# A change to a kernel

A Trainium2 kernel in raw Bass. Each change is traced through the code before it is run; then its result is given, and at the end why.

## The inputs

From the reference program:

~~~python
kernel_name = 'mk_xattn_ffn_d2_seqx_r4_8068d3'
~~~

The reference program's inputs, by name, type and shape:

~~~text
x: float32 [4, 512, 256]
ctx_1024: float32 [4, 512, 256]
mask_Bx1xSxS2_ik1: int32 [4, 1, 512, 512]
L0_xattn_wq: float32 [256, 256]
L0_xattn_bq: float32 [256]
L0_xattn_wk: float32 [256, 256]
L0_xattn_bk: float32 [256]
L0_xattn_wv: float32 [256, 256]
L0_xattn_bv: float32 [256]
L0_xattn_wo: float32 [256, 256]
L0_xattn_bo: float32 [256]
L0_xattn_pos_bias: float32 [512, 512]
L0_xattn_gamma: float32 [256]
L0_xattn_beta: float32 [256]
L0_xattn_w1: float32 [256, 1024]
L0_xattn_b1: float32 [1024]
L0_xattn_w2: float32 [1024, 256]
L0_xattn_b2: float32 [256]
L0_ffn_router_w: float32 [256, 64]
L0_ffn_router_b: float32 [64]
L0_ffn_w1: float32 [64, 256, 64]
L0_ffn_b1: float32 [64, 64]
L0_ffn_w2: float32 [64, 64, 256]
L0_ffn_b2: float32 [64, 256]
L0_ffn_sw1: float32 [2, 256, 512]
L0_ffn_sb1: float32 [2, 512]
L0_ffn_sw2: float32 [2, 512, 256]
L0_ffn_sb2: float32 [2, 256]
L1_xattn_Wq: float32 [256, 256]
L1_xattn_bq: float32 [256]
L1_xattn_Wk: float32 [256, 256]
L1_xattn_bk: float32 [256]
L1_xattn_Wv: float32 [256, 256]
L1_xattn_bv: float32 [256]
L1_xattn_Wo: float32 [256, 256]
L1_xattn_bo: float32 [256]
L1_ffn_w1: float32 [1024, 256]
L1_ffn_b1: float32 [1024]
L1_ffn_w2: float32 [256, 1024]
L1_ffn_b2: float32 [256]
~~~

## The kernel

This version passes the check below. Parts that the changes do not touch are left out, as marked.

~~~python
from contextlib import ExitStack, contextmanager
import concourse.bass as bass
from concourse import mybir
F32 = mybir.dt.float32
FR = mybir.dt.float32r
BF16 = mybir.dt.bfloat16
I32 = mybir.dt.int32
ALU = mybir.AluOpType
ACT = mybir.ActivationFunctionType
AX = mybir.AxisListType
ds = bass.ds
P = 128
B, T, D, H = 4, 512, 256, 1024
C = D // P
NT = B * T // P
TT = T // P
# ... lines 17 to 30 left out
        self.eng, self.sem, self.start, self.per, self.passed, self.k = eng, sem, start, per, passed, 0
    def inc(self, ins):
        self.k += 1
        ins.then_inc(self.sem, 1)
    def wait(self):
        self.eng.wait_ge(self.sem, self.start + self.k)
    def hold(self):
        self.wait()
        self.eng.sem_inc(self.passed, 1)
    def link(self, ins):
        self.inc(ins)
        self.wait()
    def end(self):
        assert self.k == self.per, (self.k, self.per)
def f(ap):
    return ap.bitcast(F32)
class Norm:
    def __init__(self, sb, sem, name):
        self.st6 = sb(name + "_st6", [P, TT, 6], F32)
        self.mv = sb(name + "_mv", [P, TT, 2], F32)
        self.var = sb(name + "_var", [P, TT], F32)
        self.rstd = sb(name + "_rstd", [P, TT], F32)
        self.stats = sem(name + "_stats")
        self.var_eps = sem(name + "_var_eps")
        self.root = sem(name + "_root")
        self.passed = sem("pool_passed")
def norm_stats(dve, nm, chain, src):
    for tt in range(TT):
        chain.inc(dve.bn_stats(nm.st6[:, tt, :], src(tt)))
    chain.hold()
    for tt in range(TT):
        dve.bn_aggr(nm.mv[:, tt, :], nm.st6[:, tt, :]).then_inc(nm.stats, 1)
def norm_pool(pool, nm, n, power):
    pool.wait_ge(nm.stats, n * TT + TT)
    pool.sem_inc(nm.passed, 1)
    pool.tensor_scalar(nm.var[:, :], nm.mv[:, :, 1], EPS, 0.0, ALU.add, ALU.add).then_inc(nm.var_eps, 1)
    pool.wait_ge(nm.var_eps, n + 1)
    pool.tensor_tensor(nm.rstd[:, :], nm.var[:, :], power[:, 0:TT], ALU.pow).then_inc(nm.root, 1)
def products(pe, out, lhs, rhs, chunks=C, passes=PASSES, start=True, stop=True, skip=False):
    n, m = 0, chunks * len(passes)
    for c in range(chunks):
        for a, b in passes:
            last = pe.matmul(out, lhs(a, c), rhs(b, c), start=start and n == 0, stop=stop and n == m - 1,
                             skip_group_check=skip)
            n += 1
    return last
RING = 4
# ... lines 78 to 83 stand in the diff
        self.groups, self.gated, self.skip, self.late = groups, gated, skip, late
        self.hid = [ps(f"{name}_hid{i}", [P, T], F32) for i in range(2)]
        self.y = [ps(f"{name}_y{i}", [P, 2 * D], F32) for i in range(2)]
        self.hs = sb(name + "_hs", [P, 2, T], F32)
        self.h = [sb(f"{name}_h{'hl'[i]}", [P, RING, T], FR) for i in range(2)]
        if gated:
            self.ms = sb(name + "_ms", [P, RING, T], F32)
            self.gate_used = sem(name + "_gated")
        self.hid_ready = sem(name + "_hid_ready")
        self.activated = sem(name + "_activated")
        self.hi_gated = sem(name + "_hi_gated")
        self.hi_plain = sem(name + "_hi_plain")
        self.split = sem(name + "_split")
        self.h_used = sem(name + "_h_used")
        self.y_used = sem(name + "_y_used")
    def tile(self, q, i, s, first=False):
        return Tile(q, i, s, self.skip * HT, first)
class Tile:
    def __init__(self, q, i, s, before, first):
        self.first = first
        self.q, self.i, self.t, self.n = q, i, s, q * B * HT + i * HT + s - before
        if s >= HT:
            self.i, self.t = i + 1, s - HT
def mlp_stream(eng, m, step, batch_end=None):
    for s in range(LAG):
        step(m.tile(0, m.skip, s, s == 0), m.tile(0, m.skip, s - 1) if s else None, None)
    def batch(q, i, peeled):
        def at(s):
            if not peeled or s < HT:
                return m.tile(q, i, s)
            return m.tile(q + 1, 0, s - HT, s == HT) if q + 1 < m.groups else None
        for s in range(LAG, HT + LAG):
            step(at(s), at(s - 1), at(s - LAG))
        if batch_end is not None:
            batch_end(q, i)
    for q in range(m.groups):
        last = B - 1 - (m.late if q == m.groups - 1 else 0)
        if q or m.skip < last:
            with eng.Fori(0 if q else m.skip, last) as i:
                batch(q, i, False)
        batch(q, last, True)
def mlp_pe(pe, m, weights, xt, new_group=None, p1=PASSES, p2=PASSES):
    pe.sem_inc(m.h_used, RING)
    def step(cur, _, back):
        if cur is not None:
            if new_group is not None and cur.first:
# ... lines 130 to 145 left out
def mlp_act(act, m, func, bias, scale=None):
    act.sem_inc(m.activated, 2)
    def step(cur, prev, _):
# ... lines 149 to 161 left out
def mlp_dve(dve, g, m, add_y):
# ... lines 163 to 174 left out
    def step(cur, prev, _):
# ... lines 176 to 204 left out
def split_dma(sp, s, dst, srcs):
    for j, src in enumerate(srcs):
        sp.dma_start(dst[:, j], src.rearrange("(c p) n -> p c n", p=P)).then_inc(s, 16)
def build(nc, a, out):
    with ExitStack() as whole:
        def maker(stack):
            def sb(name, shape, dt):
                return stack.enter_context(nc.sbuf_tensor(name, shape, dt))
            def ps(name, shape, dt):
                return stack.enter_context(nc.psum_tensor(name, shape, dt))
# ... lines 215 to 230 left out
        sb, _ = maker(whole)
        g.x_res = sb("x_res", [P, NT, D], F32)
        g.ident = sb("ident", [P, P], F32)
        g.power = sb("power", [P, TT], F32)
        g.cols = sb("cols", [P, sum(COLS.values())], F32)
        g.rows = sb("rows", [P, len(ROWS), D], F32)
        g.w_stage = sb("w_stage", [P, 2, 2 * H], F32)
        g.consts = sem("constants_loaded")
        g.w_staged = sem("w_stage_loaded")
        g.w_split = sem("w_split")
        g.col = lambda name, j=0: g.cols[:, col_at(name, j):col_at(name, j) + 1]
# ... lines 242 to 244 left out
        def group_buffers(stack, k):
            gsb, _ = maker(stack)
# ... lines 247 to 250 left out
        with ExitStack() as st:
# ... lines 252 to 254 left out
            with ExitStack() as st1:
                group_buffers(st1, 0)
                g.attn = maker(st1)[0]("attn", [P, NT, D], F32)
# ... lines 258 to 272 left out
def group_dma(sp, g, k, parts=range(PARTS)):
# ... lines 274 to 288 left out
def group_split(pool, g, k):
    pool.wait_ge(g.w_staged, 16 * PARTS * (k + 1))
    n = SPLITS * k
    for j, w in enumerate((g.W1, g.W2)):
# ... lines 293 to 304 left out
def early_phase(nc, g, sb, ps):
# ... lines 306 to 308 left out
    h_at = (nc.sbuf_base + 31) // 32 * 32
    h = [sb(f"f0_h{p}", [P, HR, T], FR) for p in "hl"]
    xh = sb("rt_xh", [P, TT, D], F32)
    xn_at = (nc.sbuf_base + 31) // 32 * 32
    xn = sb("rt_xn", [P, TT, D], F32)
    rws = sb("rt_rws", [P, C, P], F32)
    RW = [sb(f"rt_rw{p}", [P, C, P], FR) for p in "hl"]
    b2s = sb("rt_b2s", [P, D], F32)
    B2 = [sb(f"rt_b2{p}", [P, D], FR) for p in "hl"]
    sb2 = sb("rt_sb2", [P, D], F32)
    st6 = sb("rt_st6", [P, 4, TT, 6], F32)
    mv = sb("rt_mv", [P, 4, TT, 2], F32)
    var = sb("rt_var", [P, 4, TT], F32)
    rstd = sb("rt_rstd", [P, 4, TT], F32)
    neg = sb("rt_neg", [P, 2, TT], F32)
    shift = sb("rt_shift", [P, 2, TT], F32)
    top = sb("rt_top", [P, TT, K_TOP], F32)
    ntop = sb("rt_ntop", [P, TT], F32)
    tot = sb("rt_tot", [P, 2, TT], F32)
    pair_at = (nc.sbuf_base + 31) // 32 * 32
    lgT = sb("rt_lgT", [P, T], F32)
    cwTs = sb("rt_cwTs", [P, T], FR)
    cwx = sb("rt_cwx", [P, TT, GR, 2, EG], FR)
    cwo = sb("rt_cwo", [P, 2, 2, P], F32)
    lg = sb("rt_lg", [P, TT, E], F32)
    ex = sb("rt_ex", [P, TT, E], F32)
    left = b2s[:, :].rearrange("p (t e) -> p t e", t=TT)
    emb = sb("aft_emb", [P, TT, D], F32)
    km = sb("aft_km", [P, 3, C], F32)
    nbq = sb("aft_nbq", [P, C], F32)
    npm = sb("aft_npm", [P, TT], F32)
    gate = g.gate
    pos = nc.alloc_sbuf_tensor_at("aft_pos", [P, TT, T], F32, offset=h_at)
    sg = nc.alloc_sbuf_tensor_at("aft_sg", [P, C, T], F32, offset=xn_at)
    pair = nc.alloc_sbuf_tensor_at("aft_pair", [P, 2, C, T], F32, offset=pair_at)
    kT = [nc.alloc_sbuf_tensor_at(f"aft_kT{p}", [P, TT, D], FR, offset=g.gate_at + k * TT * D * 4)
          for k, p in enumerate("hl")]
    wst = pair[:, :, :, :].rearrange("p a c t -> p (a c t)").rearrange("p (w c n) -> p w c n", w=4, c=C)
    ek, ekv = pair[:, 0], pair[:, 1]
    W = [w[:, :, :].rearrange("p (w c) n -> p w c n", w=4) for w in g.W2[1]]
    ewT = [w[:, :, :].rearrange("p c (a n) -> p (c a) n", n=T) for w in g.W1[1]]
    HB = [ps(f"f0_hid{i}", [P, T], F32) for i in range(2)]
    YF = [ps(f"f0_y{i}", [P, 2 * D], F32) for i in range(2)]
    R = [ps(f"rt_r{i}", [P, T], F32) for i in range(4)]
    XB, YB = R[0:2], R[2:4]
    names = ("w", "wh", "wl", "sum", "beta", "hid", "act", "hi", "lo", "y", "yadd", "bn1", "mv1", "eps1", "root1", "sh1",
             "xh", "xg", "new", "bn2", "mv2", "eps2", "root2", "sh2", "xn", "sb2", "tx", "txh", "txl", "lg", "lgT", "lt",
# ... lines 356 to 362 stand in the diff
    af = {n: sem("aft_" + n) for n in names}
    s_pass = sem("dve_passed")
    s_gate = g.gate_loaded
    s_cw = [sem(f"fr_weights_stored{k}") for k in range(2)]
    def x_of(b):
        return g.x_res[:, b * TT:(b + 1) * TT, :]
    def attn_of(b):
        return g.attn[:, b * TT:(b + 1) * TT, :]
    def xT_of(b, q, c):
        return g.xT[q][:, c, b * T:(b + 1) * T]
    def embT(q, c):
        return xT_of(B - 1, q, c)
    def kT2(q, j):
        return kT[q][:, 2 * j:2 * j + 2, :]
    def weights_of(n):
        return group_weights(g, 0 if n < FIRST else 1)
    def v_banks(b):
        return HB if b < 2 else XB
    def q_banks(b):
        return YF if b < 2 else XB
    def key_banks(b):
        return XB if b else YB
    def halves(bank):
        return bank[:, :].rearrange("p (t d) -> p t d", d=D)
    with nc.Block() as block:
        @block.sync
        def _(sp):
            x, ctx = (a[n].rearrange("(t p) d -> p t d", p=P) for n in ("x", "ctx"))
            sp.dma_start(g.x_res[:, 0:TT, :], x[:, 0:TT]).then_inc(af["x"], 16)
# ... lines 392 to 401 stand in the diff
            group_dma(sp, g, 1)
            def gates(b, tiles_of_b=HT):
                sp.wait_ge(s_cw[b % 2], 32 * (b // 2 + 1))
                if b == 0:
                    sp.wait_ge(af["num"], 2 * B)
                for t in range(tiles_of_b):
                    n = b * HT + t
                    if n >= RING:
                        sp.wait_ge(s["mul"], n - RING + 1)
                    for x in range(2):
                        sp.dma_start(gate[HE * x:HE * x + HE, t % RING, :],
                                     g.cw[2 * t + x, b * T:(b + 1) * T].partition_broadcast(HE)).then_inc(s_gate[t % RING], 16)
            for b in range(B):
                if b >= B - EARLY:
                    gates(b - B + EARLY)
                if b == 1:
                    group_dma(sp, g, 2)
                sp.wait_ge(s["cwo"], b + 1)
                for x in range(2):
                    sp.dma_start(g.cw[:, b * T:(b + 1) * T].rearrange("e (j x p) -> e j x p", j=2, x=2)[:, :, x, :],
                                 cwo[E * x:E * x + E, b % 2, :, :]).then_inc(s_cw[b % 2], 16)
            gates(EARLY, AHEAD)
            for k in range(2):
                sp.wait_ge(s_cw[k], 16 * B)
        @block.gpsimd
        def _(pool):
            def root(b, k, bn, eps, rt, sh):
                pool.wait_ge(bn, TT * b + TT)
                pool.tensor_scalar(var[:, k, :], mv[:, k, :, 1], EPS, 0.0, ALU.add, ALU.add).then_inc(eps, 1)
                pool.tensor_scalar(neg[:, k, :], mv[:, k, :, 0], -1.0, 0.0, ALU.mult, ALU.add).then_inc(eps, 1)
                pool.wait_ge(eps, 2 * b + 2)
                pool.tensor_tensor(rstd[:, k, :], var[:, k, :], g.power[:, 0:TT], ALU.pow).then_inc(rt, 1)
                pool.wait_ge(rt, b + 1)
                pool.tensor_tensor(shift[:, k, :], neg[:, k, :], rstd[:, k, :], ALU.mult).then_inc(sh, 1)
            def aft_root(b, k, means, eps, done):
                pool.wait_ge(means, TT * b + TT)
                pool.tensor_scalar(var[:, k, :], mv[:, k, :, 1], EPS, 0.0, ALU.add, ALU.add).then_inc(eps, 1)
                pool.wait_ge(eps, b + 1)
                pool.tensor_tensor(rstd[:, k, :], var[:, k, :], g.power[:, 0:TT], ALU.pow).then_inc(done, 1)
            def root_emb(b):
                aft_root(b, 2, af["em"], af["ev"], af["er"])
            def root_z(b):
                aft_root(b, 3, af["zs"], af["zv"], af["zr"])
            def add_b2(b):
                pool.wait_ge(af["zn"], TT * b + TT)
                pool.tensor_tensor(attn_of(b), emb[:, :, :], tiles(g.row("b2_0"), TT), ALU.add).then_inc(af["zb"], 1)
            def add_beta(b):
                pool.wait_ge(af["ea"], TT * b + TT)
                for j in range(2):
                    part = g.x_res[:, b * TT + 2 * j:b * TT + 2 * j + 2, :]
                    pool.tensor_tensor(part, part, tiles(g.row("beta")), ALU.add).then_inc(s["beta"], 1)
            def add_sb2(b):
                pool.wait_ge(s["xn"], TT * b + TT)
                for j in range(2):
                    part = g.x_res[:, b * TT + 2 * j:b * TT + 2 * j + 2, :]
                    pool.tensor_tensor(part, part, tiles(sb2[:, :]), ALU.add).then_inc(s["sb2"], 1)
            def low_group1(j):
                w, at = (g.W1, g.W2)[j // 4], j % 4 * PIECE
                hi, lo = (w[1][q][:, :, :].rearrange("p a b -> p (a b)")[:, at:at + PIECE] for q in range(2))
# ... lines 461 to 466 stand in the diff
            pool.affine_select(out=pos[:, :, :], in_=pos[:, :, :], compare_op=ALU.is_ge, fill=0.0, base=BAND - 1,
                               pattern=[[-P, TT], [1, T]], channel_multiplier=-1).then_inc(af["band"], 1)
            pool.wait_ge(af["band"], 1)
# ... lines 470 to 475 stand in the diff
                if b:
                    pool.wait_ge(af["num"], 2 * b + 2)
                    for k in (2 * b - 2, 2 * b - 1):
                        add_beta(k)
                if b + 2 < B:
                    root_emb(b + 2)
                root_z(b)
                add_b2(b)
            pool.wait_ge(s["sum"], 1)
            for b in range(B):
                if b == 1:
                    for j in range(4):
                        low_group1(j)
                root(b, 0, s["mv1"], s["eps1"], s["root1"], s["sh1"])
                if b == 1:
                    for j in range(4, 8):
                        low_group1(j)
                if b == 0:
                    root_z(3)
                root(b, 1, s["mv2"], s["eps2"], s["root2"], s["sh2"])
                if b == 0:
                    add_b2(3)
                add_sb2(b)
            pool.wait_ge(s["y"], FIRST)
            group_split(pool, g, 2)
        @block.scalar
        def _(act):
            def relu(n):
                act.wait_ge(s["hid"], n + 1)
                if n >= 2:
                    act.wait_ge(s["lo"], n - 1)
                func, bias = (ACT.Relu, "b1_0") if n < FIRST else (ACT.Silu, "eb1")
                act.activation(hs[:, n % 2, :], HB[n % 2][:, :], func, bias=g.col(bias, n % HT)).then_inc(s["act"], 1)
            def high(n):
                act.wait_ge(s["act"], n + 1)
                if n >= FIRST:
                    act.wait_ge(s["mul"], n - FIRST + 1)
                if n >= HR:
                    act.wait_ge(s["y"], n - HR + 1)
                act.activation(h[0][:, n % HR, :], hs[:, n % 2, :], ACT.Copy).then_inc(s["hi"], 1)
            def emb_high(b):
                for c in range(C):
                    act.wait_ge(af["ett"], C * b + c + 1)
                    act.activation(embT(0, c), XB[c][:, :], ACT.Copy).then_inc(af["eth"], 1)
            def exp_k(b):
                act.wait_ge(af["nb"], b + 1)
# ... lines 522 to 526 left out
            def exp_q(b):
                if b:
                    act.wait_ge(af["y"], 2 * b)
                for c in range(C):
                    act.wait_ge(af["q"], 2 * b + c + 1)
                    act.activation(sg[:, c, :], q_banks(b)[c][:, :], ACT.Exp, bias=nbq[:, c:c + 1], scale=-1.0)\
                       .then_inc(af["e"], 1)
# ... lines 534 to 539 left out
            def ekv_high(b):
                act.wait_ge(af["den"], 2 * b + 2)
                for j in range(2):
                    act.wait_ge(af["ekvT"], 2 * b + j + 1)
                    act.activation(kT2(0, j), halves(YB[j]), ACT.Copy).then_inc(af["ekvTh"], 1)
            def y_high(b):
                for c in range(C):
                    act.wait_ge(af["y"], 2 * b + c + 1)
                    act.activation(xT_of(b, 0, c), ekv[:, c, :], ACT.Copy).then_inc(af["yh"], 1)
            def z_high(b):
                for c in range(C):
                    act.wait_ge(af["zt"], C * b + c + 1)
                    act.activation(xT_of(b, 0, c), YB[c][:, :], ACT.Copy).then_inc(af["zth"], 1)
            def high_group1(j):
                w, at = (g.W1, g.W2)[j // 4], j % 4 * PIECE
                act.activation(w[1][0][:, :, :].rearrange("p a b -> p (a b)")[:, at:at + PIECE],
                               g.w_stage[:, j // 4, at:at + PIECE], ACT.Copy).then_inc(s["g1h"], 1)
            def centre(b, k, src, dst, ready, was, uses, done):
                act.wait_ge(ready, b + 1)
                if b:
                    act.wait_ge(was, uses * b)
                for tt in range(TT):
                    act.activation(dst[:, tt, :], src[:, tt, :], ACT.Identity, bias=shift[:, k, tt:tt + 1],
                                   scale=rstd[:, k, tt:tt + 1]).then_inc(done, 1)
            def centre_xn(b):
                centre(b, 1, x_of(b), xn, s["sh2"], s["tx"], C, s["xn"])
            def turn_high(b):
                for c in range(C):
                    act.wait_ge(s["tx"], C * b + c + 1)
                    act.activation(xT_of(b, 0, c), XB[c][:, :], ACT.Copy).then_inc(s["txh"], 1)
            def logits(b):
                act.wait_ge(s["lg"], b + 1)
                if b:
                    act.wait_ge(s["lt"], b)
                act.activation(lgT[:, :], R[0][:, :], ACT.Identity, bias=g.col("rb")).then_inc(s["lgT"], 1)
            def exponentials(b):
                act.wait_ge(s["ntop"], b + 1)
                if b:
                    act.wait_ge(s["ct"], b)
                for tt in range(TT):
                    act.activation(ex[:, tt, :], lg[:, tt, :], ACT.Exp, bias=ntop[:, tt:tt + 1]).then_inc(s["ex"], 1)
            def weights(b):
                act.wait_ge(s["ct"], b + 1)
                if b >= 2:
                    act.wait_ge(s_cw[b % 2], 32 * (b // 2))
                act.activation(cwo[:, b % 2, :, :].rearrange("p j n -> p (j n)"), R[1][:, 0:2 * P], ACT.Copy)\
                    .then_inc(s["cwo"], 1)
# ... lines 587 to 597 stand in the diff
                act.activation(ewT[0][:, jc, :], YB[jc % 2][:, :], ACT.Copy).then_inc(af["ewh"], 1)
            emb_high(0)
            act.wait_ge(af["npm"], 1)
# ... lines 601 to 609 stand in the diff
            emb_high(1)
            act.wait_ge(s["w"], 32)
            act.activation(RW[0][:, :, :], rws[:, :, :], ACT.Copy).then_inc(s["wh"], 1)
            act.activation(B2[0][:, :], b2s[:, :], ACT.Copy).then_inc(s["wh"], 1)
            ekv_high(0)
            exp_k(1)
            y_high(0)
            exp_q(1)
            ek_high(1)
            z_high(0)
            for i in range(B + EARLY + 1):
                turned, early = i + 1, i + 2
                for t in range(SLOTS if i < B + EARLY else 1):
                    n = i * SLOTS + t
                    if t == 0 and 1 <= i < B:
                        if turned < B:
                            ek_high(turned)
                        z_high(i)
                    if turned < B and t == 2:
                        ekv_high(turned)
                    if early < B and t == 7:
                        exp_q(early)
                    if t == 0 and i == 3:
                        act.wait_ge(af["y"], 2 * B)
                        centre_xn(0)
                    if 1 <= n <= LAST:
                        high(n - 1)
                    if n < LAST:
                        relu(n)
                    if t == 6 and 3 <= i < B + EARLY:
                        weights(i - 3)
                    if t == 0 and 3 <= i < B + EARLY:
                        turn_high(i - 3)
                    if turned < B and t == 3:
                        y_high(turned)
                    if i == B + EARLY:
                        continue
                    if early < B and t == 1:
                        emb_high(early)
                    if early < B and t == 3:
                        exp_k(early)
                    if i == B - 1 and t < 4:
                        if t == 0:
                            act.wait_ge(g.w_staged, 16 * PARTS * 2)
                            act.wait_ge(af["out"], B)
                        high_group1(2 * t)
                        high_group1(2 * t + 1)
                    if t == 1 and i >= 3:
                        logits(i - 3)
                    if t == 4 and 2 <= i <= B + 1:
                        centre(i - 2, 0, attn_of(i - 2), xh, s["sh1"], s["new"], 1, s["xh"])
# ... lines 661 to 665 left out
        def _(dve):
# ... lines 667 to 675 left out
            def add_expert_y(b):
                dve.wait_ge(s["y"], FIRST + HT * b + HT)
                dve.wait_ge(s["out"], 2 * b + 2)
                for j in range(2):
                    dst = g.x_res[:, b * TT + 2 * j:b * TT + 2 * j + 2, :]
                    dve.tensor_tensor(dst, halves(YF[j]), dst, ALU.add).then_inc(s["yx"], 1)
            def add_y(b):
                dve.wait_ge(s["y"], HT * b + HT)
                dve.wait_ge(af["zb"], b + 1)
                for j in range(2):
                    dst = g.attn[:, b * TT + 2 * j:b * TT + 2 * j + 2, :]
# ... lines 687 to 694 left out
            def new_x(b):
                dve.wait_ge(s["xh"], TT * b + TT)
                dve.tensor_tensor(xh[:, :, :], xh[:, :, :], tiles(g.row("gamma"), TT), ALU.mult).then_inc(s["xg"], 1)
                dve.wait_ge(s["xg"], b + 1)
                dve.wait_ge(s["beta"], 2 * b + 2)
                dve.tensor_tensor(x_of(b), x_of(b), xh[:, :, :], ALU.add).then_inc(s["new"], 1)
# ... lines 701 to 732 left out
            def add_bias(b):
                dve.wait_ge(s["sb2"], 2 * b + 2)
                dve.wait_ge(s["yb"], b + 1)
                for j in range(2):
                    dst = g.x_res[:, b * TT + 2 * j:b * TT + 2 * j + 2, :]
# ... lines 738 to 748 left out
            def emb_apply(b):
                dve.wait_ge(af["er"], b + 1)
                if b:
                    dve.wait_ge(af["ett"], C * b)
                    dve.wait_ge(af["ab"], min(b, 2))
                if b >= 2:
                    dve.wait_ge(af["zt"], C * (b - 1))
                    dve.wait_ge(af["zb"], b - 1)
                for tt in range(TT):
                    dve.tensor_scalar(emb[:, tt, :], x_of(b)[:, tt, :], mv[:, 2, tt, 0:1], rstd[:, 2, tt:tt + 1],
                                      ALU.subtract, ALU.mult).then_inc(af["ea"], 1)
                dve.wait_ge(af["ea"], TT * b + TT)
                dve.tensor_tensor(emb[:, :, :], emb[:, :, :], attn_of(b), ALU.add).then_inc(af["et"], 1)
# ... lines 762 to 768 left out
            def k_max(b):
# ... lines 770 to 775 left out
                bk = g.cols[:, col_at("bk0"):col_at("bk0") + C]
# ... lines 777 to 791 left out
            def ekv_low(b):
                for j in range(2):
                    dve.wait_ge(af["ekvTh"], 2 * b + j + 1)
                    dve.tensor_tensor(kT2(1, j), halves(YB[j]), f(kT2(0, j)), ALU.subtract).then_inc(af["ekvTl"], 1)
            def den_times(b):
                for c in range(C):
                    dve.wait_ge(af["e"], 2 * b + c + 1)
                    dve.wait_ge(af["den"], 2 * b + c + 1)
                    dve.scalar_tensor_tensor(out=sg[:, c, :], in0=sg[:, c, :], scalar=1.0, in1=key_banks(b)[c][:, :],
                                             op0=ALU.add, op1=ALU.mult).then_inc(af["dm"], 1)
            def invert(b, c):
                dve.wait_ge(af["dm"], 2 * b + c + 1)
                dve.reciprocal(sg[:, c, :], sg[:, c, :]).then_inc(af["rc"], 1)
            def make_y(b):
                dve.wait_ge(af["rc"], 2 * b + 2)
                for c in range(C):
                    dve.wait_ge(af["num"], 2 * b + c + 1)
                    dve.tensor_tensor(ekv[:, c, :], YB[c][:, :], sg[:, c, :], ALU.mult).then_inc(af["y"], 1)
            def y_low(b):
                for c in range(C):
                    dve.wait_ge(af["yh"], 2 * b + c + 1)
                    dve.tensor_tensor(xT_of(b, 1, c), ekv[:, c, :], f(xT_of(b, 0, c)), ALU.subtract).then_inc(af["yl"], 1)
            def z_stats(b):
                dve.wait_ge(af["out"], b + 1)
                dve.wait_ge(af["ab"], min(b + 2, B))
                dve.wait_ge(af["ett"], C * min(b + 2, B))
                if b:
                    dve.wait_ge(af["zb"], b)
                for j in range(2):
                    dve.tensor_tensor(emb[:, 2 * j:2 * j + 2, :], halves(YB[j]),
                                      g.attn[:, b * TT + 2 * j:b * TT + 2 * j + 2, :], ALU.add).then_inc(af["z"], 1)
                dve.wait_ge(af["z"], 2 * b + 2)
                aft_stats(b, 3, emb, af["zp"], af["zs"])
            def z_scaled(b):
                dve.wait_ge(af["zr"], b + 1)
                for tt in range(TT):
                    dve.scalar_tensor_tensor(out=emb[:, tt, :], in0=emb[:, tt, :], scalar=mv[:, 3, tt, 0:1],
                                             in1=g.row("gamma"), op0=ALU.subtract, op1=ALU.mult).then_inc(af["zg"], 1)
                dve.wait_ge(af["zg"], TT * b + TT)
                for tt in range(TT):
                    dve.scalar_tensor_tensor(out=emb[:, tt, :], in0=emb[:, tt, :], scalar=rstd[:, 3, tt:tt + 1],
                                             in1=g.row("beta"), op0=ALU.mult, op1=ALU.add).then_inc(af["zn"], 1)
            def z_low(b):
                for c in range(C):
                    dve.wait_ge(af["zth"], C * b + c + 1)
                    dve.tensor_tensor(xT_of(b, 1, c), YB[c][:, :], f(xT_of(b, 0, c)), ALU.subtract).then_inc(af["ztl"], 1)
            def ew_low(jc):
                dve.wait_ge(af["ewh"], jc + 1)
                dve.tensor_tensor(ewT[1][:, jc, :], YB[jc % 2][:, :], f(ewT[0][:, jc, :]), ALU.subtract).then_inc(af["ewl"], 1)
# ... lines 841 to 851 stand in the diff
            low_weight(3, 3)
            dve.wait_ge(af["cols"], 16)
            dve.tensor_scalar(nbq[:, :], g.cols[:, col_at("bq0"):col_at("bq0") + C], -1.0, None, ALU.mult)\
               .then_inc(af["nbq"], 1)
            dve.wait_ge(af["band"], 2)
            dve.tensor_reduce(npm[:, :], pos[:, :, :], AX.X, ALU.max, negate=True).then_inc(af["npm"], 1)
            dve.wait_ge(af["nbq"], 1)
            k_max(0)
            weighted(0)
            ew_low(0)
            ew_low(1)
            dve.wait_ge(af["rest"], 32)
            emb_stats(1)
            ew_low(2)
            ew_low(3)
            ek_low(0)
            dve.wait_ge(g.consts, 16)
            emb_bias(0)
            emb_apply(1)
            den_times(0)
            emb_low(1)
            emb_bias(1)
            invert(0, 0)
            ekv_low(0)
            k_max(1)
            invert(0, 1)
            emb_stats(2)
            make_y(0)
            y_low(0)
            ek_low(1)
            z_stats(0)
            weighted(1)
            z_scaled(0)
            den_times(1)
            z_low(0)
            emb_apply(2)
            dve.wait_ge(s["wh"], 2)
            dve.tensor_tensor(RW[1][:, :, :], rws[:, :, :], f(RW[0][:, :, :]), ALU.subtract).then_inc(s["wl"], 1)
            dve.tensor_tensor(B2[1][:, :], b2s[:, :], f(B2[0][:, :]), ALU.subtract).then_inc(s["wl"], 1)
            dve.wait_ge(s["wl"], 2)
            dve.sem_inc(s_pass, 1)
            for i in range(B + EARLY + 1):
                turned, early = i + 1, i + 2
                for t in range(SLOTS if i < B + EARLY else 3):
                    n = i * SLOTS + t
                    if t == 0 and 1 <= i < B:
                        if turned < B:
# ... lines 899 to 931 left out
                    if early < B:
                        if t == 0 and i:
                            emb_apply(early)
# ... lines 935 to 955 left out
        def _(pe):
# ... lines 957 to 993 left out
            def logits(b):
                pe.wait_ge(s["wl"], 2)
# ... lines 996 to 1033 left out
            def key(b):
                pe.wait_ge(af["etl"], C * b + C)
                pe.wait_ge(af["wl"], 1 if b == 0 else 4)
                project(1, XB, af["k"])
            def value(b):
# ... lines 1039 to 1042 left out
                else:
                    pe.wait_ge(af["wl"], 2)
                project(2, v_banks(b), af["v"])
            def query(b):
                if b >= 2:
                    pe.wait_ge(af["ekv"], 2 * b + 2)
                elif b:
                    pe.wait_ge(af["e"], 2 * b)
                else:
                    pe.wait_ge(af["wl"], 3)
                project(0, q_banks(b), af["q"])
            def turn_keys(src, banks, done):
                for jc in range(TT):
                    for c in range(C):
                        at = (jc % 2) * D + c * P
                        last = pe.transpose(banks[jc // 2][:, at:at + P], src[:, c, jc * P:(jc + 1) * P], g.ident[:, :])
                    if jc % 2:
                        last.then_inc(done, 1)
            def turn_ek(b):
                pe.wait_ge(af["ek"], 2 * b + 2)
                pe.wait_ge(af["ewl"], TT)
                if b >= 2:
                    pe.wait_ge(af["e"], 2 * b + 2)
                turn_keys(ek, key_banks(b), af["ekT"])
            def turn_ekv(b):
                pe.wait_ge(af["ekv"], 2 * b + 2)
                pe.wait_ge(af["dm"], 2 * b + 2)
                if b:
                    pe.wait_ge(af["ztl"], C * b)
                turn_keys(ekv, YB, af["ekvT"])
            def weigh(banks, done):
                for c in range(C):
                    products(pe, banks[c][:, :], lambda q, jc: kT[q][:, jc, c * P:(c + 1) * P], lambda q, jc: ewT[q][:, jc, :],
                             chunks=TT).then_inc(done, 1)
            def denominators(b):
                pe.wait_ge(af["ekTl"], 2 * b + 2)
                weigh(key_banks(b), af["den"])
            def numerators(b):
                pe.wait_ge(af["ekvTl"], 2 * b + 2)
                weigh(YB, af["num"])
            def project_out(b):
                pe.wait_ge(af["yl"], 2 * b + 2)
                for tt in range(TT):
                    last = products(pe, YB[tt // 2][:, (tt % 2) * D:(tt % 2 + 1) * D],
                                    lambda q, c: xT_of(b, q, c)[:, tt * P:(tt + 1) * P], lambda q, c: W[q][:, 3, c, :],
                                    start=tt % 2 == 0, skip=True)
                last.then_inc(af["out"], 1)
            def turn_z(b):
                pe.wait_ge(af["zn"], TT * b + TT)
                for c in range(C):
                    for tt in range(TT):
                        last = pe.transpose(YB[c][:, tt * P:(tt + 1) * P], emb[:, tt, c * P:(c + 1) * P], g.ident[:, :])
                    last.then_inc(af["zt"], 1)
            def turn_ew(jc):
                pe.wait_ge(af["ew"], TT)
                if jc >= 2:
                    pe.wait_ge(af["ewl"], jc - 1)
# ... lines 1100 to 1112 stand in the diff
            denominators(0)
            turn_emb(1)
            turn_ekv(0)
            key(1)
            value(1)
            numerators(0)
            query(1)
            turn_ek(1)
            project_out(0)
            denominators(1)
            turn_z(0)
            for i in range(B + EARLY + 1):
                turned, early = i + 1, i + 2
                for t in range(SLOTS if i < B + EARLY else 2):
                    n = i * SLOTS + t
                    if t == 0 and i and turned < B:
                        denominators(turned)
                    if n == FIRST - HT:
                        output(n - 2)
                    if n < LAST:
                        hidden(n)
                    if early < B:
                        if t == 1:
                            turn_emb(early)
                        if t == 2:
                            key(early)
                        if t == 4:
                            value(early)
                        if t == 6:
                            query(early)
                    if t == 6 and 3 <= i < B + EARLY:
                        turn_weights(i - 3)
                    if 2 <= n < LAST + 2 and n != FIRST - HT:
                        output(n - 2)
                    if 3 <= i < B + EARLY:
                        if t == 0:
                            turn(i - 3)
                        if t == 1:
                            logits(i - 3)
                        if t == 2:
                            turn_logits(i - 3)
                    if turned < B:
                        if t == 1:
                            turn_ekv(turned)
                        if t == 2:
                            numerators(turned)
                        if t == 4:
# ... lines 1160 to 1166 left out
def moe_phase(nc, g, sb, ps):
    a, sem = g.a, g.sem
    m = Mlp(sb, ps, sem, "moe", GR + 1, gated=GR, skip=EARLY, late=LATE)
    with nc.Block() as block:
        @block.sync
        def _(sp):
# ... lines 1173 to 1190 left out
        def _(pool):
# ... lines 1192 to 1195 left out
        def _(pe):
# ... lines 1197 to 1200 left out
        def _(act):
# ... lines 1202 to 1204 left out
        def _(dve):
            def add_y(q, i, j, y):
                dst = g.x_res[:, ds(i * TT + 2 * j, 2), :]
# ... lines 1208 to 1228 left out
def attention_phase(nc, g, sb, ps):
# ... lines 1230 to 1274 left out
    wst = stage[:, 0:3 * C * D].rearrange("p (w c n) -> p w c n", w=3, c=C)
# ... lines 1276 to 1285 left out
    names = ("ctx", "cth", "ctl", "xn", "bo", "tp", "th", "tl", "kb", "kh", "kl", "qb", "qh", "ql", "vb", "vs", "vh", "va",
# ... lines 1287 to 1299 left out
    uses = {use: n for n, use in enumerate(order)}
# ... lines 1301 to 1303 left out
    def x_of(b):
        return lambda tt: g.x_res[:, b * TT + tt, :]
# ... lines 1306 to 1310 left out
    def x_of4(b):
        return g.x_res[:, b * TT:(b + 1) * TT, :]
# ... lines 1313 to 1317 left out
    with nc.Block() as block:
        @block.sync
        def _(sp):
            def load_ctx(b):
                if b:
                    sp.wait_ge(s["ctl"], C * b)
                sp.dma_start(cst, a["ctxT"][:, b * T:(b + 1) * T].rearrange("(c p) t -> p c t", p=P)).then_inc(s["ctx"], 16)
# ... lines 1325 to 1329 left out
            def store_heads(u, src, at, hi, lo, done):
# ... lines 1331 to 1333 left out
                for q, ready in enumerate((hi, lo)):
                    sp.wait_ge(ready, u + 1)
                    sp.dma_start(kq[u % 2, at + q, :, :], f(src[q][:, :])).then_inc(done, 16)
            def fill_half(u, half):
# ... lines 1338 to 1341 left out
                for x in range(2):
                    for k, (kl, ql) in enumerate(STACK):
# ... lines 1344 to 1386 left out
            def store_out(b):
                for j in range(2):
                    part = slice(b * TT + 2 * j, b * TT + 2 * j + 2)
                    sp.wait_ge(s["fout"], 2 * b + j + 1)
                    sp.dma_start(g.out.rearrange("(t p) d -> p t d", p=P)[:, part, :], g.x_res[:, part, :])\
                      .then_inc(s["stored"], 16)
            load_ctx(0)
            for j, n in enumerate(("wq1", "wk1", "wv1")):
                sp.dma_start(wst[:, j], a[n].rearrange("(c p) n -> p c n", p=P)).then_inc(s_w, 16)
# ... lines 1396 to 1443 left out
        def _(pool):
# ... lines 1445 to 1478 left out
            def add_bias(b):
                pool.wait_ge(s["xn"], TT * b + TT)
                x_b = g.x_res[:, b * TT:(b + 1) * TT, :]
# ... lines 1482 to 1496 left out
            def add_b2(b):
                pool.wait_ge(s["fxn"], TT * b + TT)
                x_b = g.x_res[:, b * TT:(b + 1) * TT, :]
# ... lines 1500 to 1560 left out
        def _(act):
            def split_ctx(b):
                act.wait_ge(s["ctx"], 16 * b + 16)
# ... lines 1564 to 1577 left out
            def query(u):
                act.wait_ge(s["qb"], u + 1)
                if u:
                    act.wait_ge(s_qst, 32 * u)
                act.activation(qS[0][:, :], MB[:, :], ACT.Identity, bias=g.col("bq1", u % 2)).then_inc(s["qh"], 1)
# ... lines 1583 to 1643 left out
            for u in range(-1, UNITS + 1):
                nxt = u // 2 + 1
                for st in range(STEPS):
# ... lines 1647 to 1653 left out
                    if u == -1:
                        if st == 1:
                            split_ctx(0)
                        if st == 2:
                            act.wait_ge(s_w, 48)
                            act.activation(WP[0][:, :, :, :], wst, ACT.Copy).then_inc(s_wh, 1)
# ... lines 1660 to 1663 left out
                        if st == 7:
                            query(0)
# ... lines 1666 to 1693 left out
                    if st == 4 and 0 <= u < UNITS - 1:
                        query(u + 1)
# ... lines 1696 to 1710 left out
        def _(dve):
# ... lines 1712 to 1747 left out
            def add_y(n):
# ... lines 1749 to 1754 left out
                dst = g.x_res[:, b * TT + 2 * j:b * TT + 2 * j + 2, :]
# ... lines 1756 to 1802 left out
            def ffn_add(b, banks=(0, 1)):
                dve.wait_ge(s["fb2"], b + 1)
                for j in banks:
                    dve.wait_ge(s["ffin"], 2 * b + j + 1)
                    dst = g.x_res[:, b * TT + 2 * j:b * TT + 2 * j + 2, :]
# ... lines 1808 to 1834 left out
            def tail_add(k):
                dve.wait_ge(s["ty"], HT * (k + 1))
                b = B - LATE + k
                for j in range(2):
                    dst = g.x_res[:, b * TT + 2 * j:b * TT + 2 * j + 2, :]
                    dve.tensor_tensor(dst, YF[j].rearrange("p (t d) -> p t d", d=D), dst, ALU.add).then_inc(s["tadd"], 1)
            for u in range(-1, UNITS + 1):
                nxt = u // 2 + 1
                for st in range(STEPS):
# ... lines 1844 to 1855 left out
                    if u == -1:
                        if st in (3, 4):
                            low_turn(st - 3)
                        if st == 3:
                            dve.wait_ge(s_wh, 1)
                            dve.tensor_tensor(WP[1][:, :, :, :], wst, f(WP[0][:, :, :, :]), ALU.subtract).then_inc(s_wl, 1)
# ... lines 1862 to 1925 left out
        def _(pe):
# ... lines 1927 to 1945 left out
            def query(u):
                b, m = divmod(u, 2)
                bk = spare("q", u)
                pe.wait_ge(s["tl"], 2 * b + 2)
                products(pe, bk[:, :], lambda q, c: WP[q][:, 0, c, m * P:(m + 1) * P], lambda q, c: xTa[q][:, c, :])\
                    .then_inc(s["qb"], 1)
# ... lines 1952 to 2095 left out
            for u in range(-1, UNITS + 1):
                nxt = u // 2 + 1
                for st in range(STEPS):
# ... lines 2099 to 2102 left out
                    if u == -1:
# ... lines 2104 to 2108 left out
                        if st == 7:
                            query(0)
# ... lines 2111 to 2124 left out
                    if st == 3 and 0 <= u < UNITS - 1:
                        query(u + 1)
# ... lines 2127 to 2161 left out
def kernel(**inputs):
# ... lines 2163 to 2167 left out
    def cols(x):
# ... lines 2169 to 2178 left out
    arrays = {
        "x": v["x"].reshape(B * T, D), "ctx": v["ctx_1024"].reshape(B * T, D),
        "ctxT": cc(v["ctx_1024"].reshape(B * T, D).T), "mask": v["mask_Bx1xSxS2_ik1"].reshape(B * T, T),
        "cols": cc(np.concatenate([cols(col[n]) for n in COLS], axis=1)),
        "rows": cc(np.stack([row[n] for n in ROWS])), "ident": np.eye(P, dtype=np.float32),
        "pos": v["L0_xattn_pos_bias"],
        "wq0": v["L0_xattn_wq"], "wk0": v["L0_xattn_wk"], "wv0": v["L0_xattn_wv"], "wo0": v["L0_xattn_wo"],
# ... lines 2186 to 2204 left out
~~~

## The check

Each version is built for the chip and then run in the instruction-level simulator with its race detector on. The run must end, and the outputs must be finite and agree with the reference within bounds. A version can fail by a data race, a semaphore race, a deadlock, NaN or inf, wrong values, a read of memory that it has not written, or a refusal by the build. The simulator fills memory that was never written with NaN and refuses most reads of bytes that still belong to an earlier tile.

## Change 1, to the kernel above

~~~diff
--- before.py
+++ after.py
@@ -78,6 +78,7 @@
 LAG = 2
 EARLY = 3
 AHEAD = 2
+WARM = 16
 LATE = 2
 class Mlp:
     def __init__(self, sb, ps, sem, name, groups, gated=0, skip=0, late=0):
@@ -356,7 +357,7 @@
              "lgs", "top", "ntop", "gone", "kept", "ex", "exk", "tot", "inv", "cw", "cwh", "cwl", "ct", "cwo", "cwTs", "yb",
              "out", "mul", "yx", "g1h")
     s = {n: sem("fr_" + n) for n in names}
-    names = ("x", "ctx", "id", "cols", "rest", "pos", "w", "wh", "wl", "pow", "band", "npm", "ew", "ewt", "ewh", "ewl", "nbq",
+    names = ("x", "ctx", "id", "cols", "rest", "pos", "wq0", "wk0", "wv0", "wo0", "zero", "wh", "wl", "pow", "band", "npm", "ew", "ewt", "ewh", "ewl", "nbq",
              "es", "em", "ev", "er", "ea", "et", "ab", "ett", "eth", "etl", "k", "v", "q", "km", "kb", "nb", "ek", "e", "ekv",
              "ekT", "ekTh", "ekTl", "ekvT", "ekvTh", "ekvTl", "den", "dm", "rc", "num", "y", "yh", "yl", "out",
              "z", "zp", "zs", "zv", "zr", "zg", "zn", "zb", "zt", "zth", "ztl")
@@ -392,10 +393,11 @@
             sp.dma_start(g.attn[:, 0:TT, :], ctx[:, 0:TT]).then_inc(af["ctx"], 16)
             sp.dma_start(g.ident[:, :], a["ident"]).then_inc(af["id"], 16)
             sp.dma_start(g.cols[:, :], a["cols"]).then_inc(af["cols"], 16)
+            sp.wait_ge(af["pos"], 16)
+            sp.dma_start(g.x_res[:, TT:, :], x[:, TT:]).then_inc(af["rest"], 16)
+            sp.dma_start(g.attn[:, TT:, :], ctx[:, TT:]).then_inc(af["rest"], 16)
             sp.dma_start(g.rows[:, :, :].rearrange("p r d -> p (r d)"),
                          a["rows"].rearrange("r d -> (r d)").partition_broadcast(P)).then_inc(g.consts, 16)
-            sp.dma_start(g.x_res[:, TT:, :], x[:, TT:]).then_inc(af["rest"], 16)
-            sp.dma_start(g.attn[:, TT:, :], ctx[:, TT:]).then_inc(af["rest"], 16)
             group_dma(sp, g, 0)
             sp.dma_start(rws[:, :, :], a["rw"].rearrange("(c p) n -> p c n", p=P)).then_inc(s["w"], 16)
             sp.dma_start(b2s[:, :], a["eb2"]).then_inc(s["w"], 16)
@@ -461,6 +463,7 @@
                 pool.wait_ge(s["g1h"], j + 1)
                 pool.tensor_tensor(lo, g.w_stage[:, j // 4, at:at + PIECE], f(hi), ALU.subtract).then_inc(g.w_split, 2)
             pool.memset(g.power[:, :], -0.5).then_inc(af["pow"], 1)
+            pool.memset(xh[:, 0:2, :], 0.0).then_inc(af["zero"], 1)
             pool.wait_ge(af["pow"], 1)
             root_emb(0)
             pool.wait_ge(af["pos"], 16)
@@ -470,6 +473,7 @@
             pool.affine_select(out=pos[:, :, :], in_=pos[:, :, :], compare_op=ALU.is_ge, fill=0.0, base=BAND - 1,
                                pattern=[[P, TT], [-1, T]], channel_multiplier=1).then_inc(af["band"], 1)
             root_emb(1)
+            pool.wait_ge(g.consts, 16)
             pool.tensor_tensor(sb2[:, :], g.row("sb2a"), g.row("sb2b"), ALU.add).then_inc(s["sum"], 1)
             group_split(pool, g, 0)
             for b in range(B - 1):
@@ -587,11 +591,11 @@
                 if b:
                     act.wait_ge(s["yb"], b)
                 act.activation(cwTs[:, :], R[0][:, :], ACT.Copy).then_inc(s["cwTs"], 1)
-            for j, n in enumerate(("wq0", "wk0", "wv0", "wo0")):
-                act.dma_start(wst[:, j], a[n].rearrange("(c p) n -> p c n", p=P)).then_inc(af["w"], 16)
+            for j, n in ((1, "wk0"), (2, "wv0"), (0, "wq0"), (3, "wo0")):
+                act.dma_start(wst[:, j], a[n].rearrange("(c p) n -> p c n", p=P)).then_inc(af[n], 16)
             act.dma_start(pos[:, :, :], a["pos"].rearrange("(t p) n -> p t n", p=P)).then_inc(af["pos"], 16)
-            act.wait_ge(af["w"], 64)
-            for j in (1, 2, 0, 3):
+            for j, n in ((1, "wk0"), (2, "wv0"), (0, "wq0"), (3, "wo0")):
+                act.wait_ge(af[n], 16)
                 act.activation(W[0][:, j, :, :], wst[:, j], ACT.Copy).then_inc(af["wh"], 1)
             def ew_high(jc):
                 act.wait_ge(af["ewt"], jc + 1)
@@ -601,9 +605,9 @@
             for tt in range(TT):
                 act.activation(pos[:, tt, :], pos[:, tt, :], ACT.Exp, bias=npm[:, tt:tt + 1]).then_inc(af["ew"], 1)
             exp_k(0)
+            exp_q(0)
             ew_high(0)
             ew_high(1)
-            exp_q(0)
             ew_high(2)
             ew_high(3)
             ek_high(0)
@@ -841,11 +845,11 @@
             dve.wait_ge(af["x"], 16)
             emb_stats(0)
             dve.wait_ge(af["ctx"], 16)
-            emb_apply(0)
             def low_weight(k, j):
                 dve.wait_ge(af["wh"], k + 1)
                 dve.tensor_tensor(W[1][:, j, :, :], wst[:, j], f(W[0][:, j, :, :]), ALU.subtract).then_inc(af["wl"], 1)
             low_weight(0, 1)
+            emb_apply(0)
             low_weight(1, 2)
             emb_low(0)
             low_weight(2, 0)
@@ -1100,13 +1104,16 @@
                 for tt in range(TT):
                     last = pe.transpose(YB[jc % 2][:, tt * P:(tt + 1) * P], pos[:, tt, jc * P:(jc + 1) * P], g.ident[:, :])
                 last.then_inc(af["ewt"], 1)
+            pe.wait_ge(af["zero"], 1)
+            for _ in range(WARM):
+                pe.matmul(YB[0][:, 0:D], xh[:, 0, 0:P], xh[:, 1, :], start=True, stop=True)
             pe.wait_ge(af["id"], 16)
             turn_emb(0)
             key(0)
             value(0)
+            query(0)
             turn_ew(0)
             turn_ew(1)
-            query(0)
             turn_ew(2)
             turn_ew(3)
             turn_ek(0)
~~~

### Trace

1. The hunks, in order.
 - A constant `WARM = 16`.
 - The `af` names: `"w"` goes; `"wq0"`, `"wk0"`, `"wv0"`, `"wo0"` and `"zero"` come in.
 - SP queue: a wait on `af["pos"]`; the two `rest` loads (`g.x_res`, `g.attn`, tiles `TT:`) now precede the `g.rows` load (`g.consts`).
 - Pool: `memset` of `xh[:, 0:2, :]`, incrementing `zero`.
 - Pool: `wait_ge(g.consts, 16)` before `sb2`.
 - ACT: weight DMAs in order 1, 2, 0, 3, one semaphore each, each awaited before its own copy.
 - ACT: `exp_q(0)` moves before `ew_high(0)`.
 - DVE: `emb_apply(0)` moves behind `low_weight(0, 1)`.
 - PE: 16 matmuls from `xh` into `YB[0][:, 0:D]`; `query(0)` moves before `turn_ew(0)`.

2. Names and semaphore count. Every printed use of `af["w"]` is replaced. A leftover use could only sit in omitted lines, which cannot be judged. `af` goes from 61 to 65 names and `s` has 52. The Trainium skill gives 256 semaphores per core. The other phases' lists and their release are left out, so the total cannot be formed; growth is four.

3. SP wait. Could `sp.wait_ge(af["pos"], 16)` block for ever? Its increment comes from `act.dma_start(pos[:, :, :], ...)`, the fifth DMA on ACT, with only four DMA issues and no wait before it among the printed statements. It arrives without help from SP, so no cycle closes.

4. Rows after rest. Which readers of `g.rows` run before it lands? Pool's first is `sb2 = sb2a + sb2b`, now behind `pool.wait_ge(g.consts, 16)`. Pool's `add_beta` and `add_b2` come later on that same queue. DVE has `dve.wait_ge(g.consts, 16)` before `emb_bias(0)`; `z_scaled(0)` comes later. DVE work before that wait (`emb_stats`, `emb_apply(0)`, `low_weight`, `emb_low(0)`, `nbq`, `npm`, `k_max(0)`, `ew_low`, `ek_low(0)`) uses `x`, `ctx`, `cols`, `pos` or weights where printed. The bodies of `weighted`, `emb_low` and `ek_low` are omitted. Old code read `sb2` after `root_emb(1)`, which follows the `rest` loads; the Trainium skill says one queue does not order DMA completion, and the new wait no longer leans on such an order. Pool's wait is met because SP has no wait between `rest` and rows.

5. Readers of `rest`. `dve.wait_ge(af["rest"], 32)` stands before `emb_stats(1)`. Two DMAs of 16 share it and the wait asks for the whole 32, so only both complete can satisfy it. `emb_apply(1)` follows on DVE.

6. Weight loads. Trip one: DMA of `wk0` to `wst[:, 1]`, wait `af["wk0"] >= 16`, copy to `W[0][:, 1]`, `wh` = 1. Middle trip: `wq0`, j = 0, `wh` = 3. Last: `wo0`, j = 3, `wh` = 4. DVE's `low_weight(0,1)`, `(1,2)`, `(2,0)`, `(3,3)` wait for 1, 2, 3, 4 and use the same j. PE's `key(0)` needs `wl` 1 (wk), `value` 2 (wv), `query` 3 (wq). The order matches, and each semaphore counts one DMA.
 `wst` aliases `pair`, so `exp_k(0)` overwrites part of it. `exp_k` waits on `nb`, produced by `k_max(0)`, which follows all four `low_weight` calls on DVE. PE's `key(0)` cannot release that early, because `k_max` itself comes after `low_weight(3, 3)` in the DVE queue.

7. `emb_apply(0)` behind `low_weight(0,1)`. The added dependency is on `wh >= 1`, which needs only the `wk0` load. ACT performs all four copies before `emb_high(0)`, which is what needs `emb_apply(0)` through PE. So ACT cannot be waiting on DVE when DVE waits on `wh`. `dve.wait_ge(af["ctx"], 16)` still precedes `emb_apply(0)`.

8. Reordered query, deadlock question. PE: `turn_emb(0)`, `key(0)`, `value(0)`, `query(0)`, `turn_ew(0)`. ACT: `emb_high(0)`, wait `npm`, four pos exponentials, `exp_k(0)`, `exp_q(0)`, `ew_high(0)`. DVE: `low_weight(2,0)`, `low_weight(3,3)`, `nbq`, `npm`, `k_max(0)`, `weighted(0)`, `ew_low(0)`.
 `query(0)` needs `wl` 3, which needs `emb_low(0)`, which needs `emb_high(0)`: all earlier on their queues. `exp_k(0)` needs `nb`, hence `key(0)`. `exp_q(0)` needs `q` = 1 and 2 from `query(0)`, ahead of `turn_ew(0)`. `turn_ew(0)` needs `ew` = 4, issued by ACT before `exp_k`. `turn_ew(2)` needs `ewl` 1, from `ew_low(0)` after `ew_high(0)`. Every edge points backwards; no cycle.

9. Does `exp_q(0)` see `nbq`? DVE waits `nbq >= 1` before `k_max(0)`; ACT reaches `exp_q` after `exp_k`, which waits `nb >= 1`. That orders it. Its destination `sg` is 2·512·4 = 4096 bytes, equal to `xn` at 4·256·4 = 4096, so `xh` is not covered. Banks: `query(0)` writes YF, `turn_ew` YB, `value(0)` HB; `exp_q` reads YF after its `q` count, with no later YF write printed until `query(1)`, whose `b == 1` branch waits `e >= 2`.
 `query(0)` reads `embT`; `emb_high(1)` overwrites it only after `turn_emb(1)`, later on PE.

10. Warm matmuls. Operands: `xh[:, 0, 0:P]` is [128, 128], `xh[:, 1, :]` is [128, 256], fp32 in SBUF; output [128, 256] fp32, 1 KiB, inside one bank. The sizes are legal by the skill's matmul limits, and fp32 is a type the matmul loads itself. Both slices lie within `xh[:, 0:2, :]`, which the memset writes; `pe.wait_ge(af["zero"], 1)` orders it. The memset is on SBUF, legal for Pool. All values are zero.

11. Does anything overlay `xh`? `pos` starts at `h_at` with 4·512·4 = 8192 bytes. The two `h` buffers hold 2·HR·2048 = 4096·HR bytes, so `xh` stays clear for HR of 2 or more; HR's definition is left out. `pair` starts well after. Nothing printed puts another tile on `xh`.

12. Later use of `xh` and YB[0]. ACT's `centre` writes `xh` after `sh1`, reached through Pool and DVE from PE outputs (`s["y"]`) issued long after the warm matmuls. The Trainium skill states that matmuls start and complete in program order, so those counts cover the warm reads.
 YB[0]'s next writer is `turn_ew(0)` on the same PE; ACT reads it only after `ewt`, on its last transpose. Each warm matmul is its own start/stop group, so no partial sum is left open for later `start=True` groups. No ACT or DVE access to YB precedes `ewt`, so no bank conflict arises.

13. Pool neighbours. The `xh` memset sits between the `power` memset and `wait_ge(af["pow"], 1)`; it touches disjoint bytes and its own semaphore, and `root_emb(0)` still waits on `pow`.

14. Weighing. No printed line gives a race, a cycle or an unwritten read. The riskiest new access is the unsignalled read of `xh` and write of YB[0] by the warm matmuls; `pe.wait_ge(af["zero"], 1)` and PE program order close it. Residual doubt lies in the semaphore total, HR, and unseen uses of `rows` or `af["w"]`. The forecast is a pass.

Verdict before the run: it passes the check (chance of passing: 88 in 100).

### Result

The version passed the check.

## Why change 1 passed

A near version failed with a data race:

~~~text
RaceCondition: Single-core race (core 0)
READ(rows) without proper synchronization with prior op WRITE(rows) that updates constants_loaded to 16, but this READ only waited on constants_loaded >= 0. The prior op is SDMA packets on HWDGE queue of SP (qSPDynamicHW) engines 0,1,2,3,4,5,6,7,8,9,10,11,12,13,14,15 (#6 on engine 0).
Prior Instruction I-64 :  SP DMACopy out=[dt.float32@rows_set:[[2304, 128], [1, 2304]]] in=[dt.float32@in_rows_set:[[0, 128], [1, 2304]]] queue=qSPDynamicHW mode=Copy oob_is_err=True cce_op=AluOpType.bypass single_packet=False ant_dge_precooked=True  update:S[constants_loaded]+=16
[cut]
~~~

From that version to this one:

~~~diff
--- before.py
+++ after.py
@@ -474,4 +474,5 @@
                                pattern=[[P, TT], [-1, T]], channel_multiplier=1).then_inc(af["band"], 1)
             root_emb(1)
+            pool.wait_ge(g.consts, 16)
             pool.tensor_tensor(sb2[:, :], g.row("sb2a"), g.row("sb2b"), ALU.add).then_inc(s["sum"], 1)
             group_split(pool, g, 0)
~~~

The place most likely to break was Pool's `pool.tensor_tensor(sb2[:, :], g.row("sb2a"), g.row("sb2b"), ALU.add)`. The change moves the `g.rows` load behind both `rest` loads. Before it, rows were issued first. `root_emb(1)` waits for `em`, which DVE by the printed calls produces in `emb_stats(1)` (its body is left out) after `dve.wait_ge(af["rest"], 32)`. The skill's DMA page says that each engine's increment is a strongly ordered write, landing after that engine's earlier writes. The `rest` loads span 128 partitions, so 16 engines by its rule, and the message lists engines 0 to 15 for rows. The full `rest` count therefore likely covered rows too.

With rows issued later, that count says nothing about them. The near version lacks only `pool.wait_ge(g.consts, 16)`. Its message reports a read of `rows` that "only waited on constants_loaded >= 0" against the SP DMA. The printed part does not name the reader, but the single differing line makes it likely the `sb2` add. The added wait asks for all 16 increments and also covers Pool's later `add_b2` and `add_beta`. DVE has `dve.wait_ge(g.consts, 16)` before `emb_bias(0)`. The deciding rule, from the DMA page and the message: a reader of an SP load needs a wait that covers the load's full increment, or that of a later load on the same queue and engines. Chip behaviour: not run.

The trace in hindsight. Step 4 decided it: it asked which readers run before rows land and closed on `pool.wait_ge(g.consts, 16)`. The counts recompute: 61 to 65 and 52 names, 4096 bytes each for `sg` and `xn`, 8192 for `pos`. Step 4 leaves out the strongly ordered increment, so it does not explain how the older order was protected. Step 4 also could not see `weighted`; step 6 relied on the left-out body of `k_max` for `nb`, and step 11 on the undefined HR. The pass settles, for the simulator, the semaphore total, leftover uses of `af["w"]` and early DVE reads of rows.

To carry over. When a load is moved later on a DMA queue, list every reader of its buffer and check which relied on the count of another load issued after it; each needs a wait that covers the moved load.
